# Rescheduling the per-quad interleave of preparation, routing and score work on the TensorE and VectorE streams in the retention-and-routing stage

A Trainium2 kernel in raw Bass, reviewed for correctness before it was run.

## The reference

~~~python
import numpy as np
import jax
import jax.numpy as jnp
def _softmax(x, axis=-1):
    return jax.nn.softmax(x, axis=axis)
def _gelu(x):
    return jax.nn.gelu(x, approximate=True)
def _silu(x):
    return jax.nn.silu(x)
def _sigmoid(x):
    return jax.nn.sigmoid(x)
def _layernorm(x, axis=-1, eps=1e-05):
    m = jnp.mean(x, axis=axis, keepdims=True)
    v = jnp.var(x, axis=axis, keepdims=True)
    return (x - m) / jnp.sqrt(v + eps)
def _scatter_add(tgt, idx, src, axis=0):
    return tgt.at[idx].add(src)
def _segment_sum(src, seg, n):
    return jax.ops.segment_sum(src, seg, n)
kernel_name = 'mk_audio_tower_d2_tok_audfeat512_r4_b7d00c'
def setup_inputs(seed: int=0):
    np.random.seed(seed)
    _w = jnp.asarray
    def _rec_inputs():
        import jax
        import jax.numpy as jnp
        _rk = jax.random.key(seed)
        x = -3.53888e-05 + 1.00021 * jax.random.normal(jax.random.fold_in(_rk, 1), (64, 256, 23), jnp.float32)
        return x
    x = _rec_inputs()
    def _L0_tok_setup():
        import jax, jax.numpy as jnp
        import numpy as np
        CONTEXT = 5
        DILATION = 1
        BN_EPS = 1e-05
        def _tdnn_forward(x, W, b, gamma, beta):
            B, T, D = x.shape
            L = T - (CONTEXT - 1) * DILATION
            frames = jnp.stack([jax.lax.dynamic_slice_in_dim(x, k * DILATION, L, axis=1) for k in range(CONTEXT)], axis=2)
            patches = frames.reshape(B, L, CONTEXT * D)
            y = jnp.einsum('blf,of->blo', patches, W) + b
            y = jax.nn.relu(y)
            mean = jnp.mean(y, axis=(0, 1))
            var = jnp.var(y, axis=(0, 1))
            y = (y - mean) * jax.lax.rsqrt(var + BN_EPS) * gamma + beta
            return y
        key = jax.random.key(seed)
        k1, k2, k3 = jax.random.split(key, 3)
        B, T, D, O = (64, 1024, 23, 128)
        x = jax.random.normal(k1, (B, T, D), dtype=jnp.float32)
        fan_in = D * CONTEXT
        bound = 1.0 / np.sqrt(fan_in)
        W = jax.random.uniform(k2, (O, fan_in), dtype=jnp.float32, minval=-bound, maxval=bound)
        b = jax.random.uniform(k3, (O,), dtype=jnp.float32, minval=-bound, maxval=bound)
        gamma = jnp.ones((O,), dtype=jnp.float32)
        beta = jnp.zeros((O,), dtype=jnp.float32)
        return {'x': x, 'W': W, 'b': b, 'gamma': gamma, 'beta': beta}
    _L0_tok_all = _L0_tok_setup()
    _L0_tok_in = {k: v for k, v in _L0_tok_all.items() if k in ('W', 'b', 'gamma', 'beta')}
    del _L0_tok_all
    def _L0_attn_setup():
        import jax, jax.numpy as jnp
        import numpy as np
        STAGES = 3
        CAUSAL = True
        def _positional_encoding(T, W):
            half = W // 2
            t = jnp.arange(T, dtype=jnp.float32)
            freqs = 10000.0 ** (-jnp.arange(half, dtype=jnp.float32) / half)
            phi = t[:, None] * freqs[None, :]
            return jnp.concatenate([jnp.sin(phi), jnp.cos(phi)], axis=-1)
        key = jax.random.key(seed)
        k1, k2, k3 = jax.random.split(key, 3)
        B, T, W = (4, 512, 128)
        X = jax.random.normal(k1, (B, T, W), dtype=jnp.float32)
        W_proj = jax.random.normal(k2, (W, W, STAGES + 1), dtype=jnp.float32) * 0.02
        W_filt = jax.random.normal(k3, (W, W, STAGES), dtype=jnp.float32) * 0.02
        return {'X': X, 'W_proj': W_proj, 'W_filt': W_filt}
    _L0_attn_all = _L0_attn_setup()
    _L0_attn_in = {k: v for k, v in _L0_attn_all.items() if k in ('W_proj', 'W_filt')}
    del _L0_attn_all
    def _L0_ffn_setup():
        import jax, jax.numpy as jnp
        import numpy as np
        B, L, H, E, F, C = (8, 2048, 128, 8, 256, 2)
        key = jax.random.key(seed)
        ks = jax.random.split(key, 4)
        x = jax.random.normal(ks[0], (B, L, H), jnp.float32)
        Wg = jax.random.normal(ks[1], (H, E), jnp.float32) * H ** (-0.5)
        W1 = jax.random.normal(ks[2], (E, H, F), jnp.float32) * H ** (-0.5)
        b1 = jnp.zeros((E, F), jnp.float32)
        W2 = jax.random.normal(ks[3], (E, F, H), jnp.float32) * F ** (-0.5)
        b2 = jnp.zeros((E, H), jnp.float32)
        return {'x': x, 'Wg': Wg, 'W1': W1, 'b1': b1, 'W2': W2, 'b2': b2}
    _L0_ffn_all = _L0_ffn_setup()
    _L0_ffn_in = {k: v for k, v in _L0_ffn_all.items() if k in ('Wg', 'W1', 'b1', 'W2', 'b2')}
    del _L0_ffn_all
    def _L1_attn_setup():
        import jax, jax.numpy as jnp
        import numpy as np
        import math
        HEADS = 8
        key = jax.random.key(seed)
        ks = jax.random.split(key, 9)
        B, T, E = (2, 512, 128)
        s = 1.0 / math.sqrt(E)
        return {'x': jax.random.normal(ks[0], (B, T, E), jnp.float32), 'wq': jax.random.normal(ks[1], (E, E), jnp.float32) * s, 'bq': jax.random.normal(ks[2], (E,), jnp.float32) * s, 'wk': jax.random.normal(ks[3], (E, E), jnp.float32) * s, 'bk': jax.random.normal(ks[4], (E,), jnp.float32) * s, 'wv': jax.random.normal(ks[5], (E, E), jnp.float32) * s, 'bv': jax.random.normal(ks[6], (E,), jnp.float32) * s, 'wg': jax.random.normal(ks[7], (E, E), jnp.float32) * s, 'bg': jax.random.normal(ks[8], (E,), jnp.float32) * s}
    _L1_attn_all = _L1_attn_setup()
    _L1_attn_in = {k: v for k, v in _L1_attn_all.items() if k in ('wq', 'bq', 'wk', 'bk', 'wv', 'bv', 'wg', 'bg')}
    del _L1_attn_all
    def _L1_ffn_setup():
        import jax, jax.numpy as jnp
        import numpy as np
        B, S, D = (8, 512, 128)
        FF = 512
        E = 8
        key = jax.random.key(seed)
        ks = jax.random.split(key, 7)
        s = 1.0 / np.sqrt(D)
        sf = 1.0 / np.sqrt(FF)
        return {'x': jax.random.normal(ks[0], (B, S, D), dtype=jnp.float32), 'Wg': jax.random.uniform(ks[1], (D, E), jnp.float32, -s, s), 'bg': jax.random.uniform(ks[2], (E,), jnp.float32, -s, s), 'W1': jax.random.uniform(ks[3], (E, D, FF), jnp.float32, -s, s), 'b1': jax.random.uniform(ks[4], (E, FF), jnp.float32, -s, s), 'W2': jax.random.uniform(ks[5], (E, FF, D), jnp.float32, -sf, sf), 'b2': jax.random.uniform(ks[6], (E, D), jnp.float32, -sf, sf)}
    _L1_ffn_all = _L1_ffn_setup()
    _L1_ffn_in = {k: v for k, v in _L1_ffn_all.items() if k in ('Wg', 'bg', 'W1', 'b1', 'W2', 'b2')}
    del _L1_ffn_all
    return {'x': x, 'L0_tok_W': _L0_tok_in['W'], 'L0_tok_b': _L0_tok_in['b'], 'L0_tok_gamma': _L0_tok_in['gamma'], 'L0_tok_beta': _L0_tok_in['beta'], 'L0_attn_W_proj': _L0_attn_in['W_proj'], 'L0_attn_W_filt': _L0_attn_in['W_filt'], 'L0_ffn_Wg': _L0_ffn_in['Wg'], 'L0_ffn_W1': _L0_ffn_in['W1'], 'L0_ffn_b1': _L0_ffn_in['b1'], 'L0_ffn_W2': _L0_ffn_in['W2'], 'L0_ffn_b2': _L0_ffn_in['b2'], 'L1_attn_wq': _L1_attn_in['wq'], 'L1_attn_bq': _L1_attn_in['bq'], 'L1_attn_wk': _L1_attn_in['wk'], 'L1_attn_bk': _L1_attn_in['bk'], 'L1_attn_wv': _L1_attn_in['wv'], 'L1_attn_bv': _L1_attn_in['bv'], 'L1_attn_wg': _L1_attn_in['wg'], 'L1_attn_bg': _L1_attn_in['bg'], 'L1_ffn_Wg': _L1_ffn_in['Wg'], 'L1_ffn_bg': _L1_ffn_in['bg'], 'L1_ffn_W1': _L1_ffn_in['W1'], 'L1_ffn_b1': _L1_ffn_in['b1'], 'L1_ffn_W2': _L1_ffn_in['W2'], 'L1_ffn_b2': _L1_ffn_in['b2']}
def reference(x, L0_tok_W, L0_tok_b, L0_tok_gamma, L0_tok_beta, L0_attn_W_proj, L0_attn_W_filt, L0_ffn_Wg, L0_ffn_W1, L0_ffn_b1, L0_ffn_W2, L0_ffn_b2, L1_attn_wq, L1_attn_bq, L1_attn_wk, L1_attn_bk, L1_attn_wv, L1_attn_bv, L1_attn_wg, L1_attn_bg, L1_ffn_Wg, L1_ffn_bg, L1_ffn_W1, L1_ffn_b1, L1_ffn_W2, L1_ffn_b2):
    import jax
    import jax.numpy as jnp
    def _L0_tok_ref(x, W, b, gamma, beta):
        import jax, jax.numpy as jnp
        import numpy as np
        CONTEXT = 5
        DILATION = 1
        BN_EPS = 1e-05
        def _tdnn_forward(x, W, b, gamma, beta):
            B, T, D = x.shape
            L = T - (CONTEXT - 1) * DILATION
            frames = jnp.stack([jax.lax.dynamic_slice_in_dim(x, k * DILATION, L, axis=1) for k in range(CONTEXT)], axis=2)
            patches = frames.reshape(B, L, CONTEXT * D)
            y = jnp.einsum('blf,of->blo', patches, W) + b
            y = jax.nn.relu(y)
            mean = jnp.mean(y, axis=(0, 1))
            var = jnp.var(y, axis=(0, 1))
            y = (y - mean) * jax.lax.rsqrt(var + BN_EPS) * gamma + beta
            return y
        return _tdnn_forward(x, W, b, gamma, beta)
    def _L0_attn_ref(X, W_proj, W_filt):
        import jax, jax.numpy as jnp
        import numpy as np
        STAGES = 3
        CAUSAL = True
        def _positional_encoding(T, W):
            half = W // 2
            t = jnp.arange(T, dtype=jnp.float32)
            freqs = 10000.0 ** (-jnp.arange(half, dtype=jnp.float32) / half)
            phi = t[:, None] * freqs[None, :]
            return jnp.concatenate([jnp.sin(phi), jnp.cos(phi)], axis=-1)
        B, T, W = X.shape
        x = jnp.einsum('btw,wvs->btvs', X, W_proj)
        pe = _positional_encoding(T, W)
        f = jnp.einsum('tw,wvs->tvs', pe, W_filt)
        if CAUSAL:
            x = jnp.concatenate([x, jnp.zeros_like(x)], axis=1)
            f = jnp.concatenate([f, jnp.zeros_like(f)], axis=0)
        n = x.shape[1]
        Ff = jnp.fft.rfft(f, axis=0)
        y = x[..., 0]
        for i in range(STAGES):
            Fy = jnp.fft.rfft(y, axis=1)
            y = jnp.fft.irfft(Fy * Ff[None, :, :, i], n=n, axis=1) * x[..., i + 1]
        if CAUSAL:
            y = y[:, :T]
        return y
    def _L0_ffn_ref(x, Wg, W1, b1, W2, b2):
        import jax, jax.numpy as jnp
        import numpy as np
        B, L, H, E, F, C = (8, 2048, 128, 8, 256, 2)
        b, l, h = x.shape
        e = Wg.shape[1]
        k = min(max(int(l * C / e), 1), l)
        S = jax.nn.softmax(x @ Wg, axis=-1)
        St = jnp.swapaxes(S, 1, 2)
        G, I = jax.lax.top_k(St, k)
        ex = jnp.take_along_axis(x[:, None], I[..., None], axis=2)
        hmid = jax.nn.gelu(jnp.einsum('bekh,ehf->bekf', ex, W1) + b1[None, :, None, :], approximate=False)
        out = jnp.einsum('bekf,efh->bekh', hmid, W2) + b2[None, :, None, :]
        vals = G[..., None] * out
        new_x = jnp.zeros_like(x).at[jnp.arange(b)[:, None, None], I].add(vals)
        return new_x
    def _L1_attn_ref(x, wq, bq, wk, bk, wv, bv, wg, bg):
        import jax, jax.numpy as jnp
        import numpy as np
        import math
        HEADS = 8
        B, T, E = x.shape
        H = HEADS
        D = E // H
        gammas = 1.0 - 2.0 ** (-5.0 - jnp.arange(H, dtype=jnp.float32))
        q = (x @ wq.T + bq).reshape(B, T, H, D)
        k = (x @ wk.T + bk).reshape(B, T, H, D)
        v = (x @ wv.T + bv).reshape(B, T, H, D)
        idx = jnp.arange(T)
        rel = idx[None, :] - idx[:, None]
        decay = jnp.where(rel[None] >= 0, gammas[:, None, None] ** rel[None].astype(jnp.float32), 0.0)
        scores = jnp.einsum('bihd,bjhd->bhij', q, k) / math.sqrt(D)
        scores = scores * decay[None]
        out = jnp.einsum('bhij,bjhd->bihd', scores, v).reshape(B, T, E)
        gate = jax.nn.silu(x @ wg.T + bg)
        return gate * out
    def _L1_ffn_ref(x, Wg, bg, W1, b1, W2, b2):
        import jax, jax.numpy as jnp
        import numpy as np
        B, S, D = (8, 512, 128)
        FF = 512
        E = 8
        b, s, d = x.shape
        xf = x.reshape(-1, d)
        logits = xf @ Wg + bg
        probs = jax.nn.softmax(logits, axis=-1)
        pmax = jnp.max(probs, axis=-1)
        routes = jnp.argmax(probs, axis=-1)
        xs = xf * pmax[:, None]
        out_tok = jnp.zeros_like(xf)
        for e in range(E):
            h = jax.nn.relu(xs @ W1[e] + b1[e])
            y = h @ W2[e] + b2[e]
            out_tok = jnp.where((routes == e)[:, None], y, out_tok)
        order = jnp.argsort(routes)
        return out_tok[order].reshape(b, s, d)
    h = _L0_tok_ref(x, L0_tok_W, L0_tok_b, L0_tok_gamma, L0_tok_beta)
    h = h + _L0_attn_ref(_layernorm(h, axis=-1), L0_attn_W_proj, L0_attn_W_filt)
    h = h + _L0_ffn_ref(_layernorm(h, axis=-1), L0_ffn_Wg, L0_ffn_W1, L0_ffn_b1, L0_ffn_W2, L0_ffn_b2)
    h = h + _L1_attn_ref(_layernorm(h, axis=-1), L1_attn_wq, L1_attn_bq, L1_attn_wk, L1_attn_bk, L1_attn_wv, L1_attn_bv, L1_attn_wg, L1_attn_bg)
    h = h + _L1_ffn_ref(_layernorm(h, axis=-1), L1_ffn_Wg, L1_ffn_bg, L1_ffn_W1, L1_ffn_b1, L1_ffn_W2, L1_ffn_b2)
    return h
_drawn_inputs = setup_inputs
def setup_inputs(seed=0):
    import zlib
    import numpy as np
    out = dict(_drawn_inputs(seed))
    spreads = {'L0_tok_gamma': (1.0, 0.2),
     'L0_tok_beta': (0.0, 0.1),
     'L0_ffn_b1': (0.0, 0.1),
     'L0_ffn_b2': (0.0, 0.1)}
    factors = {'L1_ffn_Wg': 8.0,
     'L1_ffn_bg': 8.0,
     'L1_ffn_W1': 8.0,
     'L1_ffn_b1': 8.0,
     'L1_ffn_W2': 7.916,
     'L1_ffn_b2': 33.513}
    for name, (base, spread) in spreads.items():
        noise = np.random.default_rng([zlib.crc32(name.encode()), seed]).standard_normal(out[name].shape)
        drawn = base * np.exp(spread * noise) if base else spread * noise
        out[name] = jnp.asarray(drawn.astype(out[name].dtype))
    for name, factor in factors.items():
        out[name] = (out[name] * factor).astype(out[name].dtype)
    return out
~~~

## The kernel before

This version passed the check below.

Parts that the change does not touch are left out, as marked.

~~~python
from contextlib import ExitStack
import concourse.bass as bass
from concourse import mybir
FP32 = mybir.dt.float32
BF16 = mybir.dt.bfloat16
I32 = mybir.dt.int32
ALU = mybir.AluOpType
ACT = mybir.ActivationFunctionType
AX = mybir.AxisListType
B, T_IN, D_IN = 64, 256, 23
CTX = 5
L = T_IN - CTX + 1
HALF = L // 2
NT = 2 * B
TOK = B * L
F = 128
QT = 4
QN = QT * HALF
QF = QT * F
NQ = NT // QT
PATCH = CTX * D_IN
EPS = 1e-5
STAGES = 3
PAD = 3 * HALF
E = 8
TOPK = L * 2 // E
F0 = 256
F1 = 512
HEADS = 8
HD = F // HEADS
CG = 32
NG = F // CG
QC = 4
NS = CG // QC
RB = 256
REG = TOK + RB
DUMMY_IN = E * REG
DUMMY_OUT = TOK
NK = (TOK + E * (RB - 1)) // RB
NK += NK % 2
TR = 6
# ... lines 42 to 54 left out
class Tools:
    def __init__(self, nc, top):
        self.nc, self.top = nc, top
    def sem(self, name):
        return self.top.enter_context(self.nc.semaphore(name))
    def sb(self, ctx, name, shape, dt=FP32):
        return ctx.enter_context(self.nc.sbuf_tensor(name, list(shape), dt))
    def ps(self, ctx, name, dt=FP32):
        return ctx.enter_context(self.nc.psum_tensor(name, [128, 2048 // (4 if dt == FP32 else 2)], dt))
def tdnn(nc, k, d, ident, small, bn, fm, filt_dram):
    ctx = ExitStack()
    with ctx:
        U = 2
# ... lines 68 to 172 left out
def first_norm(nc, k, d, ident, bn, fm, fm_rev, h0_dram):
    ctx = ExitStack()
    with ctx:
        U = 4
# ... lines 177 to 276 left out
def convolutions(nc, k, d, fm, fm_rev, filt_dram, att_dram):
    ctx = ExitStack()
    with ctx:
# ... lines 280 to 286 left out
        NB = 4
        BANKS = (B // NB) * 2 * 2
        STEPS = STAGES * NS
        TILES = 2 * STEPS
# ... lines 291 to 320 left out
        def _(pe):
            pe.wait_ge(w_in, 16)
            pe.wait_ge(zeros_set, 1)
            with pe.Fori(0, NG) as g:
                for n, (o, bg, half) in enumerate(banks()):
                    pe.wait_ge(proj_copied, g * BANKS + n + 1)
                    src = fm_rev if o else fm
                    for b in range(NB):
                        tile = 2 * (bg * NB + b) + half
# ... lines 330 to 333 left out
                for n in range(STEPS):
# ... lines 335 to 337 left out
                    for t in range(2):
                        r = 2 * n + t
                        pe.wait_ge(toep_in[r % TR], g * (16 * TILES // TR) + 16 * (r // TR) + 16)
                        for c in range(2):
                            ch = q * QC + 2 * t + c
                            tt = toep[:, r % TR, c, :]
                            near, far = (tt[:, HALF:L], tt[:, 0:HALF]) if s % 2 == 0 else (tt[:, 0:HALF], tt[:, HALF:L])
                            to = p_c[n % 4][0:HALF, (2 * t + c) * 2 * B:(2 * t + c + 1) * 2 * B]
                            y0 = 1 + (o * 4 + p) * CG + ch
# ... lines 347 to 372 left out
        def _(dve):
# ... lines 374 to 376 left out
            with dve.Fori(0, NG) as g:
                for n in range(STEPS):
# ... lines 379 to 383 left out
                    if s < STAGES - 1:
                        nxt = nxt.rearrange("t h (c b) -> t h c b", c=QC)
                        dve.tensor_tensor(nxt, y, nxt, ALU.mult).then_inc(prod_done, 1)
                    else:
                        for half in range(2):
                            dst = x[:, 0, half, 0, :].rearrange("t (b c) -> t c b", b=B)[:, q * QC:(q + 1) * QC, :]
# ... lines 390 to 392 left out
def attach_norm(nc, k, d, ident, h0_dram, att_dram, h, xf, s_tok):
    ctx = ExitStack()
    with ctx:
        U = 4
# ... lines 397 to 526 left out
def choose(nc, k, d, ident, h, s_tok, g_tok):
    ctx = ExitStack()
    with ctx:
        BG = 16
        NBG = B // BG
# ... lines 532 to 597 left out
        def _(dve):
# ... lines 599 to 610 left out
            for r in range(rounds):
                for g in range(NBG):
                    m = dve.max(m8[:, g, :], (st if r == 0 else work)[:, g, :])
                ch.link(m)
                if r < rounds - 1:
                    for g in range(NBG):
                        m = dve.match_replace(work[:, g, :], m8[:, g, :], (st if r == 0 else work)[:, g, :], -1.0)
                    ch.link(m)
            at = TOPK - 1 - 8 * (rounds - 1)
# ... lines 620 to 642 left out
def mixture0(nc, k, d, h, xf, g_tok):
    ctx = ExitStack()
    with ctx:
        CH = F0 // F
# ... lines 647 to 700 left out
        def _(dve):
            dve.sem_inc(w2_done, 4)
            dve.sem_inc(acc_done, 4)
            with dve.Fori(0, NQ) as i:
# ... lines 705 to 708 left out
                for e in range(E):
# ... lines 710 to 713 left out
                    for j in range(QT):
                        at = bass.ds(i * QF + j * F, F)
                        a = acc[:, j * F:(j + 1) * F]
                        m = dve.scalar_tensor_tensor(h[:, at] if e == E - 1 else a, p_2[e % 4][0:HALF, j * F:(j + 1) * F],
                                                     gq[:, j % 2, j // 2, e:e + 1], h[:, at] if e == 0 else a,
                                                     ALU.mult, ALU.add)
                    m.then_inc(acc_done, 1)
def retain_and_route(nc, k, d, ident, small, h, base, xs_dram, h3_dram):
    ctx = ExitStack()
    with ctx:
        HG = 4
        STEP = [(b, half, g) for b in range(2) for half in (1, 0) for g in range(HEADS // HG)]
        NH = len(STEP)
        WL = 96
# ... lines 728 to 832 left out
            def store(q, u):
                sp.wait_ge(h3_done, q + 1 + 2)
                dst = h3_dram[bass.ds(q * QN, QN), :].rearrange("(j t) f -> t j f", j=QT)
                sp.dma_start(dst, h3[:, u, :].rearrange("t (j f) -> t j f", j=QT)).then_inc(h3_out[u], 16)
            with sp.Fori(0, NQ // 2) as j:
                for u in range(2):
                    store(j * 2 + u, u)
            for u in range(2):
                sp.wait_ge(h3_out[u], 16 * (NQ // 2 + 1))
        @block.tensor
        def _(pe):
            pe.wait_ge(consts, 224)
            pe.wait_ge(set_up, 5)
            def prep_x(q, u):
                pe.wait_ge(xn_ready, q + 1)
                pe.wait_ge(state_copied, q + 1)
                for j in range(QT):
                    m = pe.transpose(p_a[:, j * HALF:(j + 1) * HALF], xn[:, u, j * F:(j + 1) * F], ident[0:HALF, 0:HALF])
                m.then_inc(xt_done, 1)
            def prep_q(q, u):
                pe.wait_ge(xt_copied, q + 1)
                pe.matmul(p_b[:, 0:QN], wq[:, :], xt[:, u, :], start=True, stop=True).then_inc(q_done, 1)
            def prep_k(q, u):
                pe.matmul(p_a[:, 0:QN], wk[:, :], xt[:, u, :], start=True, stop=True).then_inc(k_done, 1)
            def prep_v(q, u):
                pe.wait_ge(q_copied, q + 1)
                for b in range(2):
                    if b:
                        pe.wait_ge(k_copied, q + 1)
                    for half in range(2):
                        j = 2 * b + half
                        m = pe.matmul((p_b, p_a)[b][0:HALF, half * 2 * F:(half + 1) * 2 * F],
                                      xt[:, u, j * HALF:(j + 1) * HALF], wvg[:, :], start=True, stop=True)
                    m.then_inc(vg_done, 1)
            def scores(q, u, n):
                if n == 0:
                    pe.wait_ge(q_copied, q + 1)
                    pe.wait_ge(k_copied, q + 1)
                pe.wait_ge(decayed, q * NH + n + 1)
                b, half, g = STEP[n]
                tile = slice((2 * b + half) * HALF, (2 * b + half + 1) * HALF)
                pe.matmul(p_s[n % 2][0:HALF, 0:QN], kt[:, u, tile], qm[:, u, g * HG:(g + 1) * HG, tile],
                          start=True, stop=True).then_inc(s_done, 1)
            def prep_k_tokens(q, u):
                pe.wait_ge(v_added, q * 2 + 1 + 2)
                for b in range(2):
                    m = pe.matmul(p_b[0:HALF, b * F:(b + 1) * F], xt[:, u, (2 * b + 1) * HALF:(2 * b + 2) * HALF], wk[:, :],
                                  start=True, stop=True)
                m.then_inc(k_tok_done, 1)
            def prep_state(q, u):
                pe.wait_ge(v_added, q * 2 + 2 + 2)
                pe.wait_ge(k_decayed, q + 1)
                for b in range(2):
                    m = pe.matmul(p_a[:, b * F:(b + 1) * F], k_decay[:, b, :], vp[:, u, 2 * b + 1, :, 0:HD], start=True, stop=True)
                m.then_inc(state_done, 1)
            def values(q, u, n):
                if n == 0:
                    pe.wait_ge(h3_done, q + 1)
                    pe.wait_ge(v_added, q * 2 + 2 + 2)
                pe.wait_ge(decayed, q * NH + n + 1 + 2)
                b, half, g = STEP[n]
                first, last = g == 0, g == HEADS // HG - 1
                flat = vp[:, u, 2 * b + half, :, :].rearrange("t h x -> t (h x)")
                to = p_o[u][0:HALF, (2 * b + half) * F:(2 * b + half + 1) * F]
                for c in range(HG):
                    head = g * HG + c
                    at = head * (F - HD)
                    m = pe.matmul(to, probs[:, n % 4, c * HALF:(c + 1) * HALF], flat[:, at:at + F],
                                  start=(first and c == 0), stop=(last and half == 1 and c == HG - 1))
                if last and half == 0:
                    pe.wait_ge(q_decayed, q + 1 + 1)
                    pe.wait_ge(state_copied, q + 1 + 1)
                    m = pe.matmul(to, q_decay[:, u, b, :], state[:, b, :], start=False, stop=True)
                m.then_inc(av_done, 1)
            def route_x(q, u):
                pe.wait_ge(xr_ready, q + 1)
                pe.wait_ge(xr_copied, q + 1)
                for j in range(QT):
                    m = pe.transpose(p_r[:, j * HALF:(j + 1) * HALF], xr[:, u, j * F:(j + 1) * F], ident[0:HALF, 0:HALF])
                m.then_inc(xr_done, 1)
            def route_logits(q):
                pe.wait_ge(xr_copied, q + 2)
                pe.wait_ge(idx_done, q + 1)
                for j in range(QT):
                    m = pe.matmul(p_l[0:HALF, j * WL:(j + 1) * WL], xrt[:, j * HALF:(j + 1) * HALF], wg1[:, :],
                                  start=True, stop=True)
                m.then_inc(lg_done, 1)
            def route_places(q):
                pe.wait_ge(hot_ready, q + 1)
                for j in range(QT + 1):
                    to = p_l[0:HALF, QT * WL + j * E:QT * WL + (j + 1) * E]
                    if j < QT:
                        m = pe.matmul(to, before[:, :], hot[:, j, :], start=True, stop=(j == 0))
                    for i in range(j):
                        m = pe.matmul(to, ones[:, :], hot[:, i, :], start=(j == QT and i == 0), stop=(i == j - 1))
                m.then_inc(pre_done, 1)
            def quad(q, u, prep, route, place):
                for n in range(NH):
                    scores(q, u, n)
                    if n:
                        values(q, u, n - 1)
                    if n == 0:
                        prep_state(q, u)
                    if place and n == 1:
                        route_places(q - 2)
                    if prep and n == 3:
                        prep_x(q + 1, 1 - u)
                    if prep and n == 4:
                        prep_q(q + 1, 1 - u)
                        prep_k(q + 1, 1 - u)
                    if route and n == 5:
                        route_x(q - 1, 1 - u)
                    if prep and n == 6:
                        prep_v(q + 1, 1 - u)
                    if route and n == 6:
                        route_logits(q - 1)
                    if prep and n == 7:
                        prep_k_tokens(q + 1, 1 - u)
                values(q, u, NH - 1)
            prep_x(0, 0)
            prep_q(0, 0)
            prep_k(0, 0)
            prep_v(0, 0)
            prep_k_tokens(0, 0)
            quad(0, 0, True, False, False)
            quad(1, 1, True, True, False)
            for q in (2, 3):
                quad(q, q % 2, True, True, True)
            with pe.Fori(2, NQ // 2 - 1) as t:
                for u in range(2):
                    quad(t * 2 + u, u, True, True, True)
            quad(NQ - 2, 0, True, True, True)
            quad(NQ - 1, 1, False, True, True)
            route_places(NQ - 2)
            route_x(NQ - 1, 1)
            route_logits(NQ - 1)
            route_places(NQ - 1)
        @block.scalar
        def _(act):
            act.sem_inc(xr_copied, 1)
            for u in range(2):
                act.sem_inc(h3_out[u], 16)
            act.wait_ge(set_up, 5)
            def prep_x(q, u):
                act.wait_ge(k_tok_done, q + 1)
                act.wait_ge(xt_done, q + 1 + 2)
                act.activation(xt[:, u, :], p_a[:, 0:QN], ACT.Copy).then_inc(xt_copied, 1)
            def prep_q(q, u):
                act.wait_ge(s_done, q * NH + NH)
                act.wait_ge(q_done, q + 1)
                for head in range(HEADS):
                    rows, odd = slice(head // 2 * 32, head // 2 * 32 + 32), head % 2
                    act.activation(qm[rows, u, head, :], p_b[rows, 0:QN], ACT.Identity, bias=small[rows, 6 + odd:7 + odd],
                                       scale=small[rows, 2 + odd:3 + odd])
                act.wait_ge(q_decayed, q + 1)
                act.activation(q_first[:, :, :], p_b[:, 0:QN].rearrange("f (b o t) -> f b o t", b=2, o=2)[:, :, 0, :],
                               ACT.Identity, bias=small[:, 4:5]).then_inc(q_copied, 1)
            def prep_k(q, u):
                act.wait_ge(s_done, q * NH + NH)
                act.wait_ge(k_done, q + 1)
                act.activation(kt[:, u, :], p_a[:, 0:QN], ACT.Identity, bias=small[:, 5:6]).then_inc(k_copied, 1)
            def prep_silu(q, u):
                act.wait_ge(h3_done, q + 1)
                act.wait_ge(v_added, q * 2 + 2 + 2)
                act.activation(silu[:, u, :], gate[:, :], ACT.Silu).then_inc(silu_done, 1)
            def route_x(q):
                act.wait_ge(lg_done, q + 1)
                act.wait_ge(xr_done, q + 1 + 2)
                act.activation(xrt[:, :], p_r[:, 0:QN], ACT.Copy).then_inc(xr_copied, 1)
            def route_exp(q):
                act.wait_ge(z_ready, q + 1)
                act.activation(ez[:, :, :], lg[:, :, :], ACT.Exp).then_inc(ez_done, 1)
            def quad(q, u, prep, route):
                if prep:
                    prep_x(q + 1, 1 - u)
                    prep_q(q + 1, 1 - u)
                if route:
                    route_x(q - 1)
                if prep:
                    prep_k(q + 1, 1 - u)
                if route:
                    route_exp(q - 1)
                if prep:
                    prep_silu(q + 1, 1 - u)
            prep_x(0, 0)
            prep_q(0, 0)
            prep_k(0, 0)
            prep_silu(0, 0)
            quad(0, 0, True, False)
            for q in (1, 2, 3):
                quad(q, q % 2, True, True)
            with act.Fori(2, NQ // 2 - 1) as t:
                for u in range(2):
                    quad(t * 2 + u, u, True, True)
            quad(NQ - 2, 0, True, True)
            quad(NQ - 1, 1, False, True)
            route_x(NQ - 1)
            route_exp(NQ - 1)
        @block.gpsimd
        def _(pool):
            pool.memset(nhalf[:, :], -0.5)
            pool.memset(vp[:, :, :, :, :], 0.0).then_inc(set_up, 1)
            pool.wait_ge(set_up, 5)
            def rstd(q, u, var, bufs, step, done):
                _, lmv, lve, lrs = bufs
                pool.wait_ge(var, q + 1)
                apart(pool)
                ch = Chain(pool, step, q, 1)
                ch.link(pool.tensor_scalar(lve[:, u, :], lmv[:, u, :, 1], EPS, None, ALU.add))
                pool.tensor_tensor(out=lrs[:, u, :], in0=lve[:, u, :], in1=nhalf[:, :], op=ALU.pow).then_inc(done, 1)
            def send(q, u, t):
                if not (isinstance(q, int) and q == 0):
                    pool.wait_ge(sent[1 - u], (t + u) * 64)
                    pool.sem_inc(xs_free, 1)
                pool.wait_ge(idx_done, q + 2)
                apart(pool)
                for j in range(QT):
                    pool.indirect_dma_start(xs_dram[:, :], bass.IndirectOffsetOnAxis(ap=idx[:, u, j:j + 1], axis=0),
                                            xs[:, u, j * F:(j + 1) * F], None).then_inc(sent[u], 16)
            def quad(q, u, t, prep, route, place):
                if prep:
                    rstd(q + 1, 1 - u, var_p, prep_norm, pool_prep, rstd_p)
                if route:
                    rstd(q - 1, 1 - u, var_r, route_norm, pool_route, rstd_r)
                if place:
# ... lines 1058 to 1074 left out
        def _(dve):
# ... lines 1076 to 1097 left out
                for j in range(QT):
                    m = dve.tensor_scalar(to[:, u, j * F:(j + 1) * F], src(j), lmv[:, u, j, 0:1], lrs[:, u, j:j + 1],
                                          ALU.subtract, ALU.mult)
                return m
            def prep_stats(q, u):
                stats(Chain(dve, prep_step, q, 1), u, prep_norm, lambda j: h[:, bass.ds(q * QF + j * F, F)], var_p)
            def prep_xn(q, u):
                dve.wait_ge(xt_done, q + 1)
                dve.wait_ge(rstd_p, q + 1)
                apart(dve)
                normed(u, prep_norm, lambda j: h[:, bass.ds(q * QF + j * F, F)], xn).then_inc(xn_ready, 1)
            def prep_vg(q, u):
                dve.wait_ge(av_done, q * NH + NH)
                dve.wait_ge(silu_done, q + 1)
                for b in range(2):
                    dve.wait_ge(vg_done, q * 2 + b + 1 + 4)
                    src = (p_b, p_a)[b][0:HALF, :].rearrange("t (j n) -> t j n", j=2)
                    for half in range(2):
                        dve.tensor_tensor(vp[:, u, 2 * b + half, :, 0:HD], src[:, half, 0:F].rearrange("t (h x) -> t h x", h=HEADS),
                                          bvg[:, 0:F].rearrange("t (h x) -> t h x", h=HEADS), ALU.add)
                    dve.tensor_tensor(gate[:, b * 2 * F:(b + 1) * 2 * F].rearrange("t (j f) -> t j f", j=2), src[:, :, F:2 * F],
                                      bvg[:, F:2 * F].unsqueeze(1).to_broadcast([HALF, 2, F]), ALU.add).then_inc(v_added, 1)
            def prep_q_decay(q, u):
                dve.wait_ge(av_done, q * NH + NH)
                dve.wait_ge(q_copied, q + 1)
                dve.tensor_tensor(q_decay[:, u, :, :], q_first[:, :, :], decay_i[:, :].unsqueeze(1).to_broadcast([F, 2, HALF]),
                                  ALU.mult).then_inc(q_decayed, 1)
            def prep_k_decay(q):
                ch = Chain(dve, k_step, q, 1)
                dve.wait_ge(k_tok_done, q + 1 + 2)
                ch.link(dve.tensor_tensor(k_sum[:, :, :], p_b[0:HALF, 0:2 * F].rearrange("t (b f) -> t b f", b=2),
                                          bk_row[:, :].unsqueeze(1).to_broadcast([HALF, 2, F]), ALU.add))
                dve.wait_ge(state_done, q + 1)
                dve.tensor_tensor(k_decay[:, :, :], k_sum[:, :, :], decay_j[:, :].unsqueeze(1).to_broadcast([HALF, 2, F]),
                                  ALU.mult).then_inc(k_decayed, 1)
            def keep_state(q):
                dve.wait_ge(av_done, q * NH + 2 * NH)
                dve.wait_ge(state_done, q + 1 + 1)
                dve.tensor_tensor(state[:, :, :], p_a[:, 0:2 * F].rearrange("p (b f) -> p b f", b=2),
                                  same[:, :].unsqueeze(1).to_broadcast([F, 2, F]), ALU.mult).then_inc(state_copied, 1)
            def decaying(q, n):
                g = STEP[n][2]
                dve.wait_ge(av_done, q * NH + n - 3 + 2 * NH)
                dve.wait_ge(s_done, q * NH + n + 1 + 2 * NH)
                dve.tensor_tensor(probs[:, n % 4, :], p_s[n % 2][0:HALF, 0:QN],
                                  decay[:, g * HG:(g + 1) * HG, :].rearrange("t h x -> t (h x)"), ALU.mult).then_inc(decayed, 1)
            def finish(ch, q, u, t):
                dve.wait_ge(av_done, q * NH + NH + 2 * NH)
                dve.wait_ge(silu_done, q + 1 + 1)
                ch.link(dve.tensor_tensor(gated[:, :], p_o[u][0:HALF, :], silu[:, u, :], ALU.mult))
                dve.wait_ge(h3_out[u], t * 16 + 16)
                apart(dve)
                dve.tensor_tensor(h3[:, u, :], gated[:, :], h[:, bass.ds(q * QF, QF)], ALU.add).then_inc(h3_done, 1)
            def route_stats(ch, q, u):
                dve.wait_ge(h3_done, q + 1 + 2)
                stats(ch, u, route_norm, lambda j: h3[:, u, j * F:(j + 1) * F], var_r)
            def route_xn(q, u):
                dve.wait_ge(xr_done, q + 1)
                dve.wait_ge(rstd_r, q + 1)
                normed(u, route_norm, lambda j: h3[:, u, j * F:(j + 1) * F], xr).then_inc(xr_ready, 1)
            def over_e(r):
                return r4[:, r, :].unsqueeze(2).to_broadcast([HALF, QT, E])
            def over_j(c):
                return c[:, :].unsqueeze(1).to_broadcast([HALF, QT, E])
            def logits(ch, q):
                dve.wait_ge(lg_done, q + 1 + 1)
                ch.link(dve.tensor_tensor(lg[:, :, :], p_l[0:HALF, 0:QT * WL].rearrange("t (j e) -> t j e", j=QT)[:, :, 0:E], over_j(bg1), ALU.add))
                ch.link(dve.tensor_reduce(r4[:, 0, :], lg[:, :, :], AX.X, ALU.max))
                dve.tensor_tensor(lg[:, :, :], lg[:, :, :], over_e(0), ALU.subtract).then_inc(z_ready, 1)
            def choice(ch, q, u):
                dve.wait_ge(ez_done, q + 1)
                dve.tensor_reduce(r4[:, 1, :], ez[:, :, :], AX.X, ALU.add)
                ch.link(dve.tensor_reduce(r4[:, 2, :], ez[:, :, :], AX.X, ALU.max))
                dve.reciprocal(r4[:, 3, :], r4[:, 1, :])
                ch.link(dve.tensor_tensor(eq[:, :, :], ez[:, :, :], over_e(2), ALU.is_equal))
                dve.tensor_tensor(r4[:, 4, :], r4[:, 2, :], r4[:, 3, :], ALU.mult)
                ch.link(dve.tensor_tensor(eq[:, :, :], eq[:, :, :], over_j(prio), ALU.mult))
                ch.link(dve.tensor_reduce(r4[:, 5, :], eq[:, :, :], AX.X, ALU.max))
                dve.tensor_tensor(hot[:, :, :], eq[:, :, :], over_e(5), ALU.is_equal).then_inc(hot_ready, 1)
            def rows(q, u):
                dve.wait_ge(xs_free, q + 1)
                dve.tensor_tensor(xs[:, u, :].rearrange("t (j f) -> t j f", j=QT), xr[:, u, :].rearrange("t (j f) -> t j f", j=QT),
                                  r4[:, 4, :].unsqueeze(2).to_broadcast([HALF, QT, F]), ALU.mult)
            def places(ch, q, u):
                dve.wait_ge(pre_done, q + 1)
                pl = p_l[0:HALF, QT * WL:QT * WL + (QT + 1) * E]
                ch.link(dve.tensor_tensor(pz[:, :, :], pl[:, 0:QT * E].rearrange("t (j e) -> t j e", j=QT), over_j(base), ALU.add))
                dve.tensor_tensor(base[:, :], pl[:, QT * E:(QT + 1) * E], base[:, :], ALU.add)
                ch.link(dve.tensor_tensor(pz[:, :, :], pz[:, :, :], hot[:, :, :], ALU.mult))
                ch.link(dve.tensor_reduce(r4[:, 0, :], pz[:, :, :], AX.X, ALU.add))
                dve.tensor_copy(idx[:, u, :], r4[:, 0, :]).then_inc(idx_done, 1)
            ROUTE_LINKS, PLACE_LINKS = 11, 3
            def place(q, u):
                ch = Chain(dve, route_step, q, ROUTE_LINKS, ROUTE_LINKS - PLACE_LINKS)
                places(ch, q, u)
                assert ch.n == PLACE_LINKS
            def quad(q, u, t, prep, route, placing):
                if route:
                    ch = Chain(dve, route_step, q - 1, ROUTE_LINKS)
                for n in range(NH):
                    decaying(q, n)
                    if prep and n == 0:
                        prep_stats(q + 1, 1 - u)
                    if n == 1:
                        keep_state(q)
                    if placing and n == 1:
                        place(q - 2, u)
                    if route and n == 1:
                        finish(ch, q - 1, 1 - u, t - 1 if u == 0 else t)
                    if prep and n == 2:
                        prep_xn(q + 1, 1 - u)
                    if route and n == 2:
                        route_stats(ch, q - 1, 1 - u)
                    if route and n == 4:
                        route_xn(q - 1, 1 - u)
                    if prep and n == 5:
                        prep_q_decay(q + 1, 1 - u)
                    if route and n == 6:
                        logits(ch, q - 1)
                    if prep and n == 7:
                        prep_vg(q + 1, 1 - u)
                if route:
                    choice(ch, q - 1, 1 - u)
                    assert ch.n == ROUTE_LINKS - PLACE_LINKS
                if prep:
                    prep_k_decay(q + 1)
                if route:
                    rows(q - 1, 1 - u)
            prep_stats(0, 0)
            prep_xn(0, 0)
            prep_q_decay(0, 0)
            prep_vg(0, 0)
            prep_k_decay(0)
            quad(0, 0, 0, True, False, False)
            quad(1, 1, 0, True, True, False)
            for q in (2, 3):
                quad(q, q % 2, 1, True, True, True)
            with dve.Fori(2, NQ // 2 - 1) as t:
                for u in range(2):
                    quad(t * 2 + u, u, t, True, True, True)
            quad(NQ - 2, 0, NQ // 2 - 1, True, True, True)
            quad(NQ - 1, 1, NQ // 2 - 1, False, True, True)
            place(NQ - 2, 0)
            ch = Chain(dve, route_step, NQ - 1, ROUTE_LINKS)
            finish(ch, NQ - 1, 1, NQ // 2 - 1)
            route_stats(ch, NQ - 1, 1)
            route_xn(NQ - 1, 1)
            logits(ch, NQ - 1)
            choice(ch, NQ - 1, 1)
            rows(NQ - 1, 1)
            place(NQ - 1, 1)
def plan_tiles(nc, k, d, base, tab, xs_dram, h3_dram):
    ctx = ExitStack()
    with ctx:
        zeros = k.sb(ctx, "zeros", [128, RB // 128 * F])
        v = k.sb(ctx, "v_h", [1, 10, E])
        vi = k.sb(ctx, "vi_h", [1, 3, E], I32)
        kk = k.sb(ctx, "kk", [1, NK, E])
        a = k.sb(ctx, "a_h", [1, NK, E])
        ind = k.sb(ctx, "ind", [1, NK, E])
        val = k.sb(ctx, "val", [1, 2, NK, E])
        tf = k.sb(ctx, "tf", [1, 3, NK])
        consts = k.sem("consts_h")
        zero_set = k.sem("zero_set")
        ends_ready = k.sem("ends_ready")
        zero_out = k.sem("zero_out")
        step = k.sem("step_h")
        block = ctx.enter_context(nc.Block())
        @block.gpsimd
        def _(pool):
            pool.memset(zeros[:, :], 0.0).then_inc(zero_set, 1)
        def rows(ap):
            return ap.rearrange("(p r) f -> p (r f)", p=128)
        @block.sync
        def _(sp):
            sp.dma_start(kk[:, :, :], d["kk"]).then_inc(consts, 16)
            sp.dma_start(v[:, 8, :], d["region"]).then_inc(consts, 16)
            sp.dma_start(v[:, 9, :], d["number"]).then_inc(consts, 16)
            sp.wait_ge(zero_set, 1)
            sp.dma_start(rows(h3_dram[TOK:TOK + RB, :]), zeros[:, :]).then_inc(zero_out, 16)
            sp.dma_start(rows(xs_dram[DUMMY_IN:DUMMY_IN + RB, :]), zeros[:, :]).then_inc(zero_out, 16)
            sp.wait_ge(ends_ready, 1)
            for e in range(E):
                row = sp.value_load(vi[0:1, 0, e:e + 1], min_val=e * REG, max_val=e * REG + TOK)
                sp.dma_start(rows(xs_dram[bass.ds(row, RB), :]), zeros[:, :]).then_inc(zero_out, 16)
            sp.wait_ge(zero_out, 16 * (E + 2))
        @block.vector
        def _(dve):
            ch = Chain(dve, step)
            count, tiles, off, first, ones, last, region, number = (v[:, r, :] for r in (0, 1, 2, 3, 4, 5, 8, 9))
            ch.link(dve.memset(ones, 1.0))
            dve.wait_ge(consts, 48)
            dve.tensor_copy(vi[:, 0, :], base[0:1, :]).then_inc(ends_ready, 1)
            ch.link(dve.tensor_tensor(count, base[0:1, :], region, ALU.subtract))
            ch.link(dve.tensor_scalar(tiles, count, float(RB - 1), None, ALU.add))
            ch.link(dve.tensor_copy(vi[:, 1, :], tiles))
            ch.link(dve.tensor_scalar(vi[:, 2, :], vi[:, 1, :], RB.bit_length() - 1, None, ALU.logical_shift_right))
            ch.link(dve.tensor_copy(tiles, vi[:, 2, :]))
            ch.link(dve.tensor_tensor_scan(off, ones, count, 0.0, ALU.mult, ALU.add))
            ch.link(dve.tensor_tensor(off, off, count, ALU.subtract))
            ch.link(dve.tensor_tensor_scan(last, ones, tiles, 0.0, ALU.mult, ALU.add))
            ch.link(dve.tensor_tensor(first, last, tiles, ALU.subtract))
            def wide(r):
                return r.unsqueeze(1).to_broadcast([1, NK, E])
            ch.link(dve.tensor_tensor(a[:, :, :], kk[:, :, :], wide(last), ALU.is_lt))
            ch.link(dve.tensor_tensor(ind[:, :, :], kk[:, :, :], wide(first), ALU.is_ge))
            ch.link(dve.tensor_tensor(ind[:, :, :], ind[:, :, :], a[:, :, :], ALU.mult))
            ch.link(dve.tensor_tensor(a[:, :, :], kk[:, :, :], wide(first), ALU.subtract))
            ch.link(dve.tensor_scalar(a[:, :, :], a[:, :, :], float(RB), None, ALU.mult))
            for r, (start, none) in enumerate(((region, DUMMY_IN), (off, DUMMY_OUT))):
                ch.link(dve.tensor_tensor(val[:, r, :, :], a[:, :, :], wide(start), ALU.add))
                ch.link(dve.tensor_scalar(val[:, r, :, :], val[:, r, :, :], -float(none), None, ALU.add))
                ch.link(dve.tensor_tensor(val[:, r, :, :], val[:, r, :, :], ind[:, :, :], ALU.mult))
                ch.link(dve.tensor_reduce(tf[:, r, :], val[:, r, :, :], AX.X, ALU.add))
                ch.link(dve.tensor_scalar(tf[:, r, :], tf[:, r, :], float(none), None, ALU.add))
            ch.link(dve.tensor_tensor(a[:, :, :], ind[:, :, :], wide(number), ALU.mult))
            ch.link(dve.tensor_reduce(tf[:, 2, :], a[:, :, :], AX.X, ALU.add))
            ch.link(dve.tensor_copy(tab[:, :, :], tf[:, :, :]))
def mixture1(nc, k, d, ident, tab, xs_dram, h3_dram, out):
    ctx = ExitStack()
    with ctx:
        CH = F1 // F
        RP = RB // 128
        RING = 4
        TURNS = (NK - RING) // RING
        w1 = k.sb(ctx, "w1_1", [F, E * F1])
        w2 = k.sb(ctx, "w2_1", [F, E * CH * F])
        b1 = k.sb(ctx, "b1_1", [F, E * CH])
        b2 = k.sb(ctx, "b2_1", [128, E * F])
        w1e = k.sb(ctx, "w1e", [F, 2, F1])
        b1e = k.sb(ctx, "b1e", [F, 2, CH])
        xs = k.sb(ctx, "xs_i", [128, RING, RP, F])
        xt = k.sb(ctx, "xt_i", [F, 2, RB])
        h3 = k.sb(ctx, "h3_i", [128, RING, RP, F])
# ... lines 1332 to 1461 left out
        def _(dve):
# ... lines 1463 to 1469 left out
            def result(t, r4, turn):
# ... lines 1471 to 1477 left out
                dve.wait_ge(h3_in[r4], turn * 16 + 16)
                if not (isinstance(t, int) and t < RING - 2):
                    dve.wait_ge(stored, (t - RING + 1) * 16 + 32)
                dve.tensor_tensor(res[:, r4, :, :], y[:, u, :, :], h3[:, r4, :, :], ALU.add).then_inc(res_done, 1)
# ... lines 1482 to 1484 left out
            def turn(t, u, i):
                if not (isinstance(t, int) and t + 2 >= NK):
                    copy_x(t + 2, u % 2)
                result(t, u, i)
# ... lines 1489 to 1495 left out
def audio_tower(nc, d, out):
    top = ExitStack()
    with top:
        k = Tools(nc, top)
        h0_dram = nc.dram_tensor("h0_dram", [HALF, NT * F], FP32)
        att_dram = nc.dram_tensor("att_dram", [NG, HALF, 2, B * CG], FP32)
        filt_dram = nc.dram_tensor("filt_dram", [2, STAGES, F, PAD], FP32)
# ... lines 1503 to 1521 left out
        xs_dram = nc.dram_tensor("xs_dram", [DUMMY_IN + RB, F], FP32)
        h3_dram = nc.dram_tensor("h3_dram", [TOK + RB, F], FP32)
# ... lines 1524 to 1547 left out
def kernel(**inputs):
# ... lines 1549 to 1578 left out
    d = {n: nc.dram_tensor(f"in_{n}", v.shape, mybir.dt.from_np(v.dtype), kind="ExternalInput").ap()
         for n, v in rows.items()}
    out = nc.dram_tensor("out", (TOK + RB, F), FP32, kind="ExternalOutput").ap()
# ... lines 1582 to 1585 left out
~~~

## The change

The retention stage software-pipelines four pieces of work: the scores and values of quad q, the projections of quad q+1, the routing of quad q-1 and the placement (`place`) of quad q-2. This version moves the projections of the next quad earlier in the eight-step loop, on both the matmul side and the vector side. The routing transposes, the logits and the expert choice move later, so that the next quad's operands are ready sooner and routing fills the end of the quad. The instructions and semaphores stay the same; only their places in the two streams change.

~~~diff
--- before.py
+++ after.py
@@ -934,21 +934,21 @@
                     if n == 0:
                         prep_state(q, u)
                     if place and n == 1:
                         route_places(q - 2)
+                    if prep and n == 2:
+                        prep_x(q + 1, 1 - u)
                     if prep and n == 3:
-                        prep_x(q + 1, 1 - u)
-                    if prep and n == 4:
                         prep_q(q + 1, 1 - u)
                         prep_k(q + 1, 1 - u)
-                    if route and n == 5:
-                        route_x(q - 1, 1 - u)
                     if prep and n == 6:
                         prep_v(q + 1, 1 - u)
                     if route and n == 6:
+                        route_x(q - 1, 1 - u)
+                    if route and n == 7:
                         route_logits(q - 1)
-                    if prep and n == 7:
-                        prep_k_tokens(q + 1, 1 - u)
+                if prep:
+                    prep_k_tokens(q + 1, 1 - u)
                 values(q, u, NH - 1)
             prep_x(0, 0)
             prep_q(0, 0)
             prep_k(0, 0)
@@ -1199,31 +1199,29 @@
                     if prep and n == 0:
                         prep_stats(q + 1, 1 - u)
                     if n == 1:
                         keep_state(q)
-                    if placing and n == 1:
+                    if placing and n == 2:
                         place(q - 2, u)
-                    if route and n == 1:
-                        finish(ch, q - 1, 1 - u, t - 1 if u == 0 else t)
-                    if prep and n == 2:
+                    if prep and n == 1:
                         prep_xn(q + 1, 1 - u)
                     if route and n == 2:
+                        finish(ch, q - 1, 1 - u, t - 1 if u == 0 else t)
+                    if route and n == 3:
                         route_stats(ch, q - 1, 1 - u)
                     if route and n == 4:
                         route_xn(q - 1, 1 - u)
                     if prep and n == 5:
                         prep_q_decay(q + 1, 1 - u)
-                    if route and n == 6:
-                        logits(ch, q - 1)
-                    if prep and n == 7:
+                    if prep and n == 6:
                         prep_vg(q + 1, 1 - u)
-                if route:
-                    choice(ch, q - 1, 1 - u)
-                    assert ch.n == ROUTE_LINKS - PLACE_LINKS
                 if prep:
                     prep_k_decay(q + 1)
                 if route:
+                    logits(ch, q - 1)
+                    choice(ch, q - 1, 1 - u)
                     rows(q - 1, 1 - u)
+                    assert ch.n == ROUTE_LINKS - PLACE_LINKS
             prep_stats(0, 0)
             prep_xn(0, 0)
             prep_q_decay(0, 0)
             prep_vg(0, 0)
~~~

## The check

The check is the build for the chip, then a run in the instruction-level simulator with its race detector on. The run must end, and the outputs must be finite and agree with the reference within bounds. The ways it can end:

A. it passes
B. a data race: two accesses to the same memory (SBUF, PSUM or DRAM) that nothing orders, a PSUM bank conflict among them
C. a semaphore race: a wait that different increments can meet, or an increment or clear that is not ordered with a wait and can change what the wait sees
D. deadlock or hang: instructions wait on each other for ever, whether the build finds the cycle, the simulator stops, or the run times out
E. NaN or inf turns up in an output or on the way
F. wrong values: finite, but they differ from the reference by more than the check allows
G. a read of memory that was never written or still holds another tile's data, or an access out of bounds
H. the build refuses the kernel: no space, an operand or instruction that the hardware rules do not allow, or a check of the builder such as low-precision accumulation
I. the chip stops the program with an error

## The review, before the run

Only the PE and DVE orders move. The ACT order does not, so each ACT wait must be replayed against the new PE order.

**Order per quad after the change**
- PE: `prep_x(q+1)` at n=2, `prep_q`/`prep_k(q+1)` at n=3, `prep_v(q+1)` and then `route_x(q-1)` at n=6, `route_logits(q-1)` at n=7, then `prep_k_tokens(q+1)` and `values(7)`.
- ACT: `prep_x(q+1)`, `prep_q(q+1)`, `route_x(q-1)`, `prep_k(q+1)`, `route_exp(q-1)`, `prep_silu(q+1)`.
- DVE: `prep_xn` at n=1, `place` and `finish` at n=2, `route_stats` at n=3, `route_xn` at n=4, `prep_q_decay` at n=5, `prep_vg` at n=6. After the loop come `prep_k_decay`, `logits`, `choice` and `rows`.

**Quad 0 (no routing)**
- PE `prep_x(1)` needs `state_copied` from `keep_state(0)` and `xn_ready` from `prep_xn(1)`. DVE issues both at n=1, so they arrive.
- ACT goes straight from `prep_q(1)` to `prep_k(1)`, so `prep_v(1)` gets its `k_copied`.
- DVE blocks in `prep_vg(1)` before `decaying(0,7)`. PE needs only decays up to 5 to reach `prep_v(1)`, so there is no cycle.

**Quad 1, the first with `route=True`**
- PE reaches n=6 and enters `prep_v(2)`. The b=0 half runs on `q_copied`. The b=1 half does `pe.wait_ge(k_copied, q + 1)`, which is `k_copied >= 3`.
- `k_copied` is raised by ACT `prep_k`, once per quad. `scores` waits on `q + 1` without an offset, so the count starts at 0. The value 3 therefore requires ACT `prep_k(2)`.
- ACT has finished `prep_x(2)` and `prep_q(2)` and stands in `route_x(0)`, before `prep_k(2)`. It waits `act.wait_ge(xr_done, q + 1 + 2)`, which is 3.
- The offsets (`+ 2` here, `q + 1` in `route_xn`) imply a primed value of 2. The third increment is PE `route_x(0)`.
- PE `route_x(0)` now stands after `prep_v(2)` at n=6. Previously it stood at n=5, ahead of `prep_v`.
- PE waits for ACT `prep_k(2)`, ACT waits for PE `route_x(0)`, and each is behind the other's blocked wait in an in-order stream. DVE then stops in `prep_vg(2)` at the second `vg_done` wait.
- The b=1 wait is a real write-after-read guard, because `prep_v` overwrites the K result in `p_a`. No hidden priming of `k_copied` can satisfy it without breaking the passing version.
- Hidden priming lines are the only unseen input, and the offsets fix them.

**Checked and safe**
- `p_a`: `prep_x` waits `state_copied`, and `prep_k` follows `xt_copied`. Moving both earlier keeps the guards.
- `p_b`: `prep_state` waits `k_decayed` before the next `prep_q`. `prep_k_tokens` waits for the first `v_added` of the quad.
- `vp` and `gate`: `prep_vg` waits `av_done` through quad q-1, and `silu_done`.
- `xn`: `prep_xn` waits `xt_done` and `rstd_p`. Pool serves prep before route, which matches the DVE order.
- `probs` and `p_s`: the waits in `decaying` and `scores` are untouched.
- Route chain: `place(q-2)` still precedes `finish(q-1)`, so `route_step` rises in the same order. The links before the moved assertion still total 8, since `rows` adds none.
- `p_r`, `xrt`: `xr_copied` and `lg_done` still guard reuse.
- Shapes, dtypes and arithmetic are unchanged, so build refusal, NaN or wrong values have no new source. The hand-placed semaphore cycle would first show when the run stops.

The place that deserves least trust is PE n=6, with `prep_v(q + 1, 1 - u)` ahead of `route_x(q - 1, 1 - u)`.

A 2%, B 2%, C 1%, D 93%, E 0.5%, F 0.5%, G 0.5%, H 0.4%, I 0.1%.

Forecast: D

## The result

The version deadlocked.

~~~text
DeadlockException: Deadlock detected!
simulate(): machine quiescent with 17 timeline(s) still parked — deadlock:
  core 0 I-3891: parked on DeviceAcquire { device: Engine { engine: PE, component: WAIT_STAGE }, role: OTHER, parts: DeviceParts { mask: 65535, mode: 0 } }
  core 0 I-3891: parked on SemWait { wait: SyncWait { sync_type: semaphore, id: 196, ant_name: Some("k_copied"), wait_mode: sem_ge_imm, wait_value: Some(3), wait_reg: None }, receive_overhead_ns: 29 }
  core 0 I-3892: parked on DeviceAcquire { device: Engine { engine: PE, component: WAIT_STAGE }, role: OTHER, parts: DeviceParts { mask: 65535, mode: 0 } }
  core 0 I-3894: parked on DeviceAcquire { device: Engine { engine: PE, component: WAIT_STAGE }, role: OTHER, parts: DeviceParts { mask: 65535, mode: 0 } }
  core 0 I-4777: parked on SemWait { wait: SyncWait { sync_type: semaphore, id: 212, ant_name: Some("xr_done"), wait_mode: sem_ge_imm, wait_value: Some(3), wait_reg: None }, receive_overhead_ns: 8 }
  core 0 I-4779: parked on DeviceAcquire { device: Engine { engine: Activation, component: WAIT_STAGE }, role: OTHER, parts: DeviceParts { mask: 65535, mode: 0 } }
  core 0 I-4987: parked on SemWait { wait: SyncWait { sync_type: semaphore, id: 186, ant_name: Some("var_p"), wait_mode: sem_ge_imm, wait_value: Some(4), wait_reg: None }, receive_overhead_ns: 8 }
  core 0 I-5392: parked on SemWait { wait: SyncWait { sync_type: semaphore, id: 197, ant_name: Some("vg_done"), wait_mode: sem_ge_imm, wait_value: Some(10), wait_reg: None }, receive_overhead_ns: 7 }
  core 0 I-5393: parked on DeviceAcquire { device: Engine { engine: DVE, component: WAIT_STAGE }, role: OTHER, parts: DeviceParts { mask: 65535, mode: 0 } }
  core 0 I-5394: parked on DeviceAcquire { device: Engine { engine: DVE, component: WAIT_STAGE }, role: OTHER, parts: DeviceParts { mask: 65535, mode: 0 } }
  core 0 I-5396: parked on DeviceAcquire { device: Engine { engine: DVE, component: WAIT_STAGE }, role: OTHER, parts: DeviceParts { mask: 65535, mode: 0 } }
  core 0 I-8777: parked on SemWait { wait: SyncWait { sync_type: semaphore, id: 208, ant_name: Some("h3_done"), wait_mode: sem_ge_reg, wait_value: None, wait_reg: Some("SP_tmp_3697") }, receive_overhead_ns: 0 }
  Core 0: ACT waits for PE, PE waits for ACT.
  The program has branches, so an instruction said to be still to come may never run.
  Core 0: ACT is stuck at I-4777 (Activation, kernel.py:1001): xr_done (Sem212) is 2 and must be >= 3. PE I-3898 (Matmult, kernel.py:911) would add 1, but comes 6 instructions after I-3891, where PE is stuck; 7 more instructions would add to it.
[cut]
~~~

## The repair

A later version passed the same check. Against the failing version:

~~~diff
--- before.py
+++ after.py
@@ -1000,23 +1000,21 @@
                 act.wait_ge(xr_done, q + 1 + 2)
                 act.activation(xrt[:, :], p_r[:, 0:QN], ACT.Copy).then_inc(xr_copied, 1)
             def route_exp(q):
                 act.wait_ge(z_ready, q + 1)
                 act.activation(ez[:, :, :], lg[:, :, :], ACT.Exp).then_inc(ez_done, 1)
             def quad(q, u, prep, route):
                 if prep:
                     prep_x(q + 1, 1 - u)
                     prep_q(q + 1, 1 - u)
+                    prep_k(q + 1, 1 - u)
                 if route:
                     route_x(q - 1)
-                if prep:
-                    prep_k(q + 1, 1 - u)
-                if route:
                     route_exp(q - 1)
                 if prep:
                     prep_silu(q + 1, 1 - u)
             prep_x(0, 0)
             prep_q(0, 0)
             prep_k(0, 0)
             prep_silu(0, 0)
             quad(0, 0, True, False)
             for q in (1, 2, 3):
~~~

## Why

The fault is an order mismatch between two in-order streams, made by moving one call on TensorE and leaving ScalarE alone.

**Code order on the two engines, in the `quad` bodies**
- PE after the change, at n=6: `prep_v(q + 1, 1 - u)`, then `route_x(q - 1, 1 - u)`. Before the change `route_x` stood at n=5, ahead of `prep_v`.
- ACT, unchanged: `prep_x`, `prep_q`, then `route_x(q - 1)`, then `prep_k(q + 1, 1 - u)`.

**What each one waits for**
- PE `prep_v` has `pe.wait_ge(k_copied, q + 1)` before its b=1 half. `k_copied` rises at the end of ACT `prep_k`.
- ACT `route_x` has `act.wait_ge(xr_done, q + 1 + 2)`. `xr_done` rises at the end of PE `route_x`.

So on PE the wait for `k_copied` stands before the increment of `xr_done`. On ACT the wait for `xr_done` stands before the increment of `k_copied`. Neither stream can pass its wait.

**The numbers**
Quad 0 has `route` false, so neither `route_x` runs and the cycle is absent. Quad 1 is the first with both parts. PE runs `prep_v(2)` there and waits for `k_copied` to reach 2 + 1 = 3, which is the value on I-3891. ACT runs `route_x(0)` and waits for `xr_done` to reach 0 + 1 + 2 = 3, which is I-4777 at kernel.py:1001.

The tool reports `xr_done (Sem212) is 2 and must be >= 3`. It says the next increment, I-3898 at kernel.py:911, lies behind I-3891 on PE. Line 911 is the transpose in PE `route_x`. Seven more instructions would add to the semaphore. PE `route_x` is emitted eight times (quads 1, 2 and 3, two in the loop, the last two quads, and the tail). I-3898 is therefore the first, and the value 2 is priming.

**The other parked engines follow**
- DVE waits for `vg_done` 10, which is 2·2 + 1 + 1 + 4, the b=1 half of `prep_vg(2)`. PE has not produced it.
- Pool waits for `var_p` 4, the statistics of quad 3, which DVE issues in quad 2.
- SP waits on `h3_done` against a register whose value is not shown.

**The repair**
It moves ACT `prep_k(q + 1, 1 - u)` ahead of `route_x(q - 1)`. `prep_k(2)` waits for `k_done`, which PE raises at n=3, and for `s_done` 24. The offset `2 * NH` in `decaying` implies 16 of priming, so 24 needs only the scores of quad 0. ACT can then raise `k_copied` to 3 before it stops at `xr_done`. PE finishes `prep_v(2)` and reaches `route_x(0)`, which frees ACT.

This is a cure. The wait that stops `prep_v` from overwriting the K result in `p_a` stays, and no count was changed. Dropping the second `if prep:` and `if route:` only joins the blocks around the moved call.

The repair hunk changes no PE or DVE line. The earlier `prep_x`, `prep_q` and `prep_k`, the later `prep_k_tokens` and `route_logits`, and the whole DVE reordering remain in a version that passes. They have nothing to do with the fault.

Putting PE `route_x` back ahead of `prep_v` would also break this cycle; that is not run. Part of the tool's output is cut, and the lines that prime `xr_done`, `vg_done` and `s_done` are left out, but the printed values agree with the offsets in the code.

## On a chip

The chip should hang in the same way. The Trainium skill's page on TensorE says that matmuls keep program order, with only weight loads pulled ahead, and that ScalarE is strictly first in, first out; its page "Debugging Trainium Hangs" lists unsatisfiable semaphore waits as a cause of a hang. This rests on those pages and on the code's order; no run on a chip is shown.

## The review in hindsight

The review forecast D and named the cycle that the tool reports, with the same trip and the same two values: `k_copied` 3 on PE and `xr_done` 3 on ACT, in quad 1. It also foresaw DVE stopping at the second `vg_done` wait of `prep_vg(2)`, and the tool shows that wait at 10.

The deciding step was its opening remark: "The ACT order does not, so each ACT wait must be replayed against the new PE order." Writing the three orders side by side put `prep_v` before `route_x` on PE and `route_x` before `prep_k` on ACT. The next useful step was not to stop at quad 0, where `route` is false, but to replay quad 1 as well.

It also asked whether unseen priming could satisfy the wait, and closed that with the argument that `k_copied` guards the reuse of `p_a`. The tool's value of 2 for `xr_done` confirms the priming it inferred.

No real flaw shows. The statement that the chain links "still total 8" leaned on the existing assertion, because the body of `stats` is left out. The build passed that assertion.

## What to carry to other kernels

When work is reordered on one engine of a hand-synchronised pipeline, list the new order beside the unchanged order of every engine that shares a semaphore with it. For each pair of calls whose relative order changed, check that the partner engine meets their waits and increments in a compatible order. Replay each trip that first turns on an optional part, since here quad 0 skipped routing and ran past the place where quad 1 stopped. Repair the order, not the guard: the passing version moved one call and kept every wait.
